# A change to a kernel

A Trainium2 kernel in raw Bass for eight cores. Each change is traced through the code before it is run; then its result is given, and at the end why.

## The inputs

The reference program's inputs, by name, type and shape, before any split over the cores:

~~~text
x: float32 [64, 64, 112, 112]
L0_conv_weight: float32 [64, 64]
L0_conv_bias: float32 [64]
L0_conv_offsets: int32 [64, 2]
L1_conv_weights: float32 [64, 8]
~~~

## The kernel

This version passes the check below. Lines that stand in the diff are not repeated here, as marked.

~~~python
from contextlib import ExitStack
import concourse.bass as bass
from concourse import mybir
import numpy as np
CORES = 8
P = 128
C = 64
BATCH, H, W = 64, 112, 112
IMAGES = BATCH // CORES
HALVES = P // C
IMAGE = C * H * W
SHARE = IMAGES * IMAGE
NORM_GROUPS = 32
MEMBERS = P // NORM_GROUPS
PAD = 3
HALO = -(-(PAD * W + PAD) // 64) * 64
BANK = 512
PAIRS = IMAGES // 2
PLANE = H * W
PIECE = 4 * W
PIECES = PLANE // PIECE
GROUP_PIECES = 2
GROUP = GROUP_PIECES * PIECE
GROUPS = PLANE // GROUP
CHUNK_GROUPS = 2
CHUNK = CHUNK_GROUPS * GROUP
CHUNK_PIECES = CHUNK // PIECE
# ... lines 28 to 48 stand in the diff
IDENTITY, SAME_GROUP, FIRST_TAP = 0, P, 2 * P
PARITY = FIRST_TAP + TAP_COLUMNS
ROW_LIMIT = PARITY + HALVES
SIGNS = ROW_LIMIT + HALVES
W0_ROW = SIGNS + MEMBERS - 1
# ... lines 54 to 60 stand in the diff
    x_pairs = x[HALO:HALO + SHARE].rearrange("(n p f) -> n p f", n=PAIRS, p=P)
    x_elements = x.rearrange("(n o) -> n o", o=1)
    out_pairs = out.rearrange("b c h w -> (b c h w)").rearrange("(n p f) -> n p f", n=PAIRS, p=P)
    channel_offsets = offsets.rearrange("(c h) d -> c h d", h=HALVES)[:, 0, :]
    channel_parameters = parameters.rearrange("(c h) d -> c h d", h=HALVES)[:, 0, :]
    with ExitStack() as ctx:
        def sb(name, shape, dt=f32):
            return ctx.enter_context(nc.sbuf_tensor(name, shape, dt))
        def sem(name):
            return ctx.enter_context(nc.semaphore(name))
        pairs = [sb(f"pairs{b}", [P, PLANE]) for b in range(PAIR_BUFS)]
        shifted = [sb(f"shifted{j}", [P, CHUNK]) for j in range(CHUNKS)]
        square_out = sb("square_out", [P, GROUP])
        params = sb("params", [P, PARAMETERS])
        identity = sb("identity", [P, C])
        group_mean = sb("group_mean", [P, C])
        group_share = sb("group_share", [P, C])
        w0_unmoved = sb("w0_unmoved", [P, C])
        w0_moved = sb("w0_moved", [P, C])
        w1_blocks = sb("w1_blocks", [P, C])
        w0_plain = sb("w0_plain", [P, 2, C])
        w0_swapped = sb("w0_swapped", [P, 2, C])
# ... lines 83 to 89 stand in the diff
        moments = sb("moments", [P, 3])
# ... lines 91 to 97 stand in the diff
        offs_f = sb("offs_f", [P, 2])
        flat_shift = sb("flat_shift", [P, 1])
        unmoved = sb("unmoved", [P, 1])
        to_other = sb("to_other", [P, 1])
        gather_shift = sb("gather_shift", [P, 1])
        start = sb("start", [P, CHUNKS], i32)
        index = sb("index", [P, PAIRS, CHUNKS], i32)
# ... lines 105 to 113 stand in the diff
        starts_ready, index_ready, shifted_cleared = sem("starts_ready"), sem("index_ready"), sem("shifted_cleared")
        x_loaded = [[sem(f"x_loaded{b}_{j}") for j in range(CHUNKS)] for b in range(PAIR_BUFS)]
        stored = [[sem(f"stored{b}_{j}") for j in range(CHUNKS)] for b in range(PAIR_BUFS)]
# ... lines 117 to 131 stand in the diff
            return n // PAIR_BUFS + 1
        def chunk_span(j):
            return slice(j * CHUNK, (j + 1) * CHUNK)
        def pieces_of(t, g):
# ... lines 136 to 143 stand in the diff
        chains.append(("x1", PAIRS - 1))
        def x_chain(n):
            return chains.index(("x", n))
# ... lines 147 to 198 stand in the diff
            for j in range(CHUNKS):
                nc.gpsimd.memset(shifted[j][:], 0.0).then_inc(shifted_cleared, 1)
            pool.wait_ge(matrices_ready, 1)
            for j in range(TAPS):
                nc.gpsimd.tensor_scalar(w1_diagonals[:, j, :], identity[:], column(W1_ROW + j), 1.0,
                                        ALU.mult, ALU.mult).then_inc(w1_spread, 1)
            pool.wait_ge(shifted_cleared, CHUNKS)
            for n in range(PAIRS):
                pool.wait_ge(index_ready, n + 1)
                pool.wait_ge(x_loaded[n % PAIR_BUFS][GATHER_AFTER], 16 * pair_uses(n))
                for j in range(CHUNKS):
                    if n > 0:
                        pool.wait_ge(l0_filled, (n - 1) * GROUPS + (j + 1) * CHUNK_GROUPS)
                    nc.gpsimd.indirect_dma_start(
                        shifted[j][:], None, x_elements,
                        bass.IndirectOffsetOnAxis(ap=index[:, n, j:j + 1], axis=0),
                        bounds_check=SHARE + 2 * HALO - 1, oob_is_err=False).then_inc(gathered[j], 16)
        @block.scalar
        def _(act):
            def square(n, g):
                t = n * GROUPS + g
                act.wait_ge(l0_added, t + 1)
                if t > 0:
                    act.wait_ge(squares_summed, t)
# ... lines 223 to 235 stand in the diff
            def x1_root(n):
                act.wait_ge(variance_ready, x1_chain(n) + 1)
# ... lines 238 to 272 stand in the diff
            def then(ins):
                nonlocal steps
                steps += 1
                ins.then_inc(dve_step, 1)
                dve.wait_ge(dve_step, steps)
            V = nc.vector
            V.memset(to_other[LOW, :], float(C * PLANE))
            V.memset(to_other[HIGH, :], -float(C * PLANE))
            dve.wait_ge(offsets_loaded, 32)
            then(V.tensor_copy(offs_f[:], offs[:]))
            then(V.scalar_tensor_tensor(flat_shift[:], offs_f[:, 0:1], float(W), offs_f[:, 1:2], ALU.mult, ALU.add))
            then(V.tensor_scalar(unmoved[:], flat_shift[:], 0.0, None, ALU.is_equal))
            then(V.scalar_tensor_tensor(gather_shift[:], unmoved[:], SKIPPED, flat_shift[:], ALU.mult, ALU.add))
            then(V.tensor_tensor(gather_shift[:], gather_shift[:], to_other[:], ALU.add))
            dve.wait_ge(starts_ready, 1)
            for n in range(PAIRS):
                V.tensor_scalar(index[:, n, :], start[:], gather_shift[:], float(n * HALVES * IMAGE),
                                ALU.add, ALU.add).then_inc(index_ready, 1)
            dve.wait_ge(params_loaded, 32)
            V.tensor_scalar(identity[:], params[:, IDENTITY:IDENTITY + P:HALVES], 1.0, None, ALU.mult)
            V.tensor_scalar(group_mean[:], params[:, SAME_GROUP:SAME_GROUP + P:HALVES], 1 / HALVES, None, ALU.mult)
            V.tensor_scalar(group_share[:], params[:, SAME_GROUP:SAME_GROUP + P:HALVES], 1 / (HALVES * PLANE), None,
                            ALU.mult).then_inc(matrices_ready, 1)
            for side in range(2):
                for k in range(PAD):
                    past, op = ((0.0, ALU.is_lt), (float(PAD - 1), ALU.is_gt))[side]
                    V.tensor_scalar(row_mask[:, side, k:k + 1], offs_f[:, 0:1], float(k), past, ALU.add, op)
                    V.tensor_scalar(col_mask[:, side, k:k + 1], offs_f[:, 1:2], float(k), past, ALU.add, op)
            w0_rows = params[:, W0_ROW:W0_ROW + C]
            then(V.tensor_scalar(w0_unmoved[:], w0_rows, unmoved[:], None, ALU.mult))
            then(V.tensor_tensor(w0_moved[:], w0_rows, w0_unmoved[:], ALU.subtract))
            def piece_stats(n, k):
                if k % CHUNK_PIECES == 0:
                    dve.wait_ge(x_loaded[n % PAIR_BUFS][k // CHUNK_PIECES], 16 * pair_uses(n))
                return V.bn_stats(bn[:, k, :], pair(n)[:, k * PIECE:(k + 1) * PIECE])
            def x_moments():
                then(V.bn_aggr(moments[:, 0:2], bn[:].rearrange("p k s -> p (k s)")))
                V.tensor_scalar(moments[:, 2:3], column(SIGNS), moments[:, 0:1], None, ALU.mult) \
                    .then_inc(moments_ready, 1)
            def next_pieces(n, first, end):
                for k in range(first, end):
                    ins = piece_stats(n, k)
                    if k == PIECES - 1:
                        then(ins)
                        x_moments()
# ... lines 318 to 325 stand in the diff
                then(V.tensor_tensor(x_small[:, 0, :], stats[:, :, 2], stats[:, :, 2], ALU.mult))
                V.scalar_tensor_tensor(x_small[:, 1, :], x_small[:, 0, :], EPS, stats[:, :, 1], ALU.add, ALU.add) \
                    .then_inc(variance_ready, 1)
            def x_weights(n):
                s = x_small
                dve.wait_ge(root_ready, x_chain(n) + 1)
                then(V.reciprocal(s[:, 0, :], s[:, 2, :]))
                then(V.tensor_tensor(s[:, 3, :], s[:, 0, :], s[:, 1, :], ALU.mult))
                then(V.scalar_tensor_tensor(s[:, 4, :], s[:, 3, :], -0.5, s[:, 0, :], ALU.mult, ALU.mult))
                then(V.scalar_tensor_tensor(s[:, 5, :], s[:, 4, :], 1.5, s[:, 0, :], ALU.add, ALU.mult))
                V.scalar_tensor_tensor(w0_plain[:, n % 2, :], w0_unmoved[:], s[:, 5, 0:1], identity[:],
                                       ALU.mult, ALU.add)
                V.tensor_scalar(w0_swapped[:, n % 2, :], w0_moved[:], s[:, 5, 1:2], None, ALU.mult) \
# ... lines 339 to 347 stand in the diff
                V.reduce_sum(x1_totals[:], x1_sums[:, n % 2, :, :], AX).then_inc(moments_ready, 1)
# ... lines 349 to 355 stand in the diff
                V.tensor_scalar(s[:, 1:2], s[:, 4:5], -1.0, EPS, ALU.mult, ALU.add).then_inc(variance_ready, 1)
            def x1_weights(n):
                s = x1_small
                dve.wait_ge(root_ready, x1_chain(n) + 1)
                then(V.reciprocal(s[:, 0:1], s[:, 2:3]))
                then(V.scalar_tensor_tensor(s[:, 3:4], s[:, 0:1], s[:, 1:2], s[:, 0:1], ALU.mult, ALU.mult))
                then(V.tensor_scalar(s[:, 4:5], s[:, 3:4], -0.5, 1.5, ALU.mult, ALU.add))
                then(V.tensor_tensor(s[:, 5:6], s[:, 0:1], s[:, 4:5], ALU.mult))
                V.scalar_tensor_tensor(w1_scaled[:, n % 2, :], w1_blocks[:], s[:, 5:6], identity[:],
# ... lines 365 to 372 stand in the diff
                for side, at in ((0, 0), (1, CHUNKS - 1)):
                    if j == at:
                        first = side * (CHUNK - PAD * W)
                        outer = shifted[j][:, first:first + PAD * W].rearrange("p (h w) -> p h w", w=W)
                        then(V.copy_predicated(outer, row_mask[:, side, :].unsqueeze(2).to_broadcast([P, PAD, W]),
                                               mean.to_broadcast([P, PAD, W])))
                columns = bass.AP(tensor=shifted[j], offset=0,
                                  ap=[[CHUNK, P], [W, CHUNK_ROWS], [W - PAD, 2], [1, PAD]])
                V.copy_predicated(
                    columns, col_mask[:].unsqueeze(1).to_broadcast([P, CHUNK_ROWS, 2, PAD]),
                    mean.unsqueeze(3).to_broadcast([P, CHUNK_ROWS, 2, PAD])).then_inc(edges_fixed, 1)
# ... lines 384 to 397 stand in the diff
            x_bias(0)
            edge(0, 1)
            for n in range(PAIRS):
# ... lines 401 to 410 stand in the diff
                    if n > 1:
                        if g == 0:
                            x1_moments(n - 1)
                        if g == 1:
                            x1_variance(n - 1)
                        if g == 2:
                            x1_weights(n - 1)
                        if g == 3:
                            x1_bias(n - 1)
# ... lines 420 to 428 stand in the diff
                    taken += STATS_BETWEEN[0]
                    x1_variance(0)
                    next_pieces(1, taken, taken + STATS_BETWEEN[1])
                    taken += STATS_BETWEEN[1]
                    dve.wait_ge(w1_taken, 1)
                    x1_weights(0)
                    x1_bias(0)
                    next_pieces(1, taken, PIECES)
                    x_variance(1)
                    edge(1, 0)
                    x_weights(1)
                    x_bias(1)
                    edge(1, 1)
            x1_moments(PAIRS - 1)
# ... lines 443 to 586 stand in the diff
    same_group = np.kron(np.eye(NORM_GROUPS), np.ones((MEMBERS, MEMBERS)))
    first_tap = (partition // HALVES * TAP_STRIDE * HALVES + half)[:, None]
    taps = (np.arange(TAP_COLUMNS)[None, :] - (TAPS - 1) * HALVES - first_tap) % P == 0
    parity = np.stack([half == 0, half == 1], axis=1)
    far = 4 * H
    limits = np.stack([np.where(half == 0, 0, -far), np.where(half == 1, PAD - 1, far)], axis=1)
    signs = np.array([[1, 1, -1, -1], [1, -1, 1, -1], [1, -1, -1, 1]])[:, member].T
    return np.concatenate([np.eye(P), same_group, taps, parity, limits, signs], axis=1).astype(np.float32)
def kernel(**inputs):
    import concourse.bacc as bacc
    from concourse.bass_utils import run_bass_kernel_spmd
    nc = bacc.Bacc("TRN2", target_bir_lowering=False, num_devices=CORES)
    w0, w1, b0, offsets = (np.repeat(np.asarray(inputs[name]), HALVES, axis=0) for name in
                           ("L0_conv_weight", "L1_conv_weights", "L0_conv_bias", "L0_conv_offsets"))
    shared = {"in_offsets": offsets,
              "in_parameters": np.concatenate([_constants(), w0, w1, b0[:, None]], axis=1)}
    x = np.ascontiguousarray(inputs["x"]).reshape(-1)
    around = np.zeros(HALO, x.dtype)
    x = np.concatenate([around, x, around])
    per_core = [{"in_x": x[c * SHARE:(c + 1) * SHARE + 2 * HALO], **shared}
                for c in range(CORES)]
    args = [nc.dram_tensor(name, a.shape, mybir.dt.from_np(a.dtype), kind="ExternalInput").ap()
            for name, a in per_core[0].items()]
    out = nc.dram_tensor("out", (IMAGES, C, H, W), mybir.dt.float32, kind="ExternalOutput").ap()
    build(nc, *args, out)
    results = run_bass_kernel_spmd(nc, per_core, core_ids=list(range(CORES))).results
    return np.concatenate([r["out"] for r in results])
~~~

## The check

Each version is built for the chip and then run in the instruction-level simulator with its race detector on. The run must end, and the outputs must be finite and agree with the reference within bounds. A version can fail by a data race, a semaphore race, a deadlock, NaN or inf, wrong values, a read of memory that it has not written, or a refusal by the build. The simulator fills memory that was never written with NaN and refuses most reads of bytes that still belong to an earlier tile.

## Change 1, to the kernel above

~~~diff
--- before.py
+++ after.py
@@ -28,21 +28,21 @@
 CHUNK_ROWS = CHUNK // W
 CHUNKS = PLANE // CHUNK
 PAIR_BUFS = 3
-SLOTS = 3
+L0_SLOTS, L1_BANKS = 2, 3
 LOW, HIGH = slice(0, C), slice(C, P)
-LAYER1_AFTER = [(0,) * 14, (1,) * 11 + (0,) * 3, (0,) * 3 + (1,) * 11, (1,) * 14]
-LAYER1_BETWEEN = 3
-STATS_AFTER = [(0, 0, 0, 0, 2, 2, 0, 0, 2, 2, 0, 0, 2, 2), (2, 2, 2, 2, 2, 2, 2, 2, 3, 3, 3, 3, 0, 0),
-               (2, 2, 2, 2, 2, 2, 2, 2, 3, 3, 3, 3, 0, 0), (0,) * 14]
+DUOS_AFTER = [(0,) * 7, (0, 1, 0, 1, 0, 1, 0), (1,) * 7, (1,) * 7]
+DUOS_BETWEEN = 2
+STATS_AFTER = [(0, 0, 0, 0, 2, 2, 0, 0, 2, 2, 0, 0, 2, 2), (2, 2, 2, 3, 3, 3, 3, 3, 3, 4, 0, 0, 0, 0),
+               (2, 2, 2, 3, 3, 3, 3, 3, 3, 4, 0, 0, 0, 0), (0,) * 14]
 STATS_BETWEEN = (4, 4)
 GATHER_AFTER = 4
 LOADS_AFTER = 3
-LAST_STATS_AFTER = 1
+STORES_AHEAD = 2
 EPS = 1e-5
 SKIPPED = float(1 << 25)
 assert PLANE % CHUNK == 0 and PIECE <= BANK and IMAGES * IMAGE + 2 * HALO < 1 << 24
 assert all(sum(pieces) == PIECES for pieces in STATS_AFTER[1:-1])
-assert sum(sum(counts) for counts in LAYER1_AFTER) + LAYER1_BETWEEN <= PAIRS * GROUPS
+assert CHUNK_GROUPS == 2 and sum(sum(duos) for duos in DUOS_AFTER) + DUOS_BETWEEN == (PAIRS - 1) * CHUNKS - 2
 TAPS = 8
 TAP_STRIDE = TAPS // 2
 TAP_COLUMNS = P + (TAPS - 1) * HALVES
@@ -54,7 +54,7 @@
 W1_ROW = W0_ROW + C
 BIAS = W1_ROW + TAPS
 PARAMETERS = BIAS + 1
-SWAPPED_MEAN, GROUP_BIAS, SWAPPED_STATS = 3, 4, 8
+PLAIN_STATS, SWAPPED_STATS, PLAIN_MEAN, SWAPPED_MEAN, GROUP_BIAS = 0, 4, 8, 9, 10
 def build(nc, x, offsets, parameters, out):
     f32, i32 = mybir.dt.float32, mybir.dt.int32
     ALU, ACT, AX = mybir.AluOpType, mybir.ActivationFunctionType, mybir.AxisListType.X
@@ -83,7 +83,7 @@
         w1_scaled = sb("w1_scaled", [P, 2, C])
         minus_bias0 = sb("minus_bias0", [P, 2, 1])
         bias_and_mean = sb("bias_and_mean", [P, 1])
-        bias1 = sb("bias1", [P, 2, 1])
+        bias1 = sb("bias1", [P, 2, 2])
         shift_guess = sb("shift_guess", [P, 2, 1])
         group_bias = sb("group_bias", [P, 1])
         bn = sb("bn", [P, PIECES, 6])
@@ -91,7 +91,7 @@
         x1_sums = sb("x1_sums", [P, 2, 2, GROUPS])
         x1_totals = sb("x1_totals", [P, 2])
         x_stats = sb("x_stats", [P, 2, 2, 3])
-        x1_stats = sb("x1_stats", [P, 2])
+        x1_stats = sb("x1_stats", [P, 3])
         x_small = sb("x_small", [P, 6, 2])
         x1_small = sb("x1_small", [P, 6])
         offs = sb("offs", [P, 2], i32)
@@ -105,9 +105,9 @@
         col_mask = sb("col_mask", [P, 2, PAD], i32)
         row_mask = sb("row_mask", [P, 2, PAD], i32)
         w1_diagonals = pairs[PAIR_BUFS - 1][:, 0:TAPS * C].rearrange("p (j c) -> p j c", j=TAPS)
-        slots = [ctx.enter_context(nc.psum_tensor(f"slot{s}", [P, GROUP_PIECES, BANK], f32)) for s in range(SLOTS)]
-        stats_ps = ctx.enter_context(nc.psum_tensor("stats_ps", [P, BANK], f32))
-        mean_ps = ctx.enter_context(nc.psum_tensor("mean_ps", [P, BANK], f32))
+        slots = [ctx.enter_context(nc.psum_tensor(f"slot{s}", [P, GROUP_PIECES, BANK], f32)) for s in range(L0_SLOTS)]
+        l1_banks = [ctx.enter_context(nc.psum_tensor(f"l1_bank{b}", [P, BANK], f32)) for b in range(L1_BANKS)]
+        small_ps = ctx.enter_context(nc.psum_tensor("small_ps", [P, BANK], f32))
         params_loaded, offsets_loaded = sem("params_loaded"), sem("offsets_loaded")
         matrices_ready, w1_spread, w1_placed = sem("matrices_ready"), sem("w1_spread"), sem("w1_placed")
         w1_taken = sem("w1_taken")
@@ -117,15 +117,17 @@
         gathered = [sem(f"gathered{j}") for j in range(CHUNKS)]
         edges_fixed = sem("edges_fixed")
         x_summed, l0_filled, l1_filled = sem("x_summed"), sem("l0_filled"), sem("l1_filled")
-        l0_added, l1_evacuated = sem("l0_added"), sem("l1_evacuated")
+        l0_added, l1_evacuated, l1_added = sem("l0_added"), sem("l1_evacuated"), sem("l1_added")
         squares_summed = sem("squares_summed")
-        moments_ready, stats_ready = sem("moments_ready"), sem("stats_ready")
+        moments_ready, plain_stats, stats_ready = sem("moments_ready"), sem("plain_stats"), sem("stats_ready")
+        plain_mean = sem("plain_mean")
         variance_ready, root_ready = sem("variance_ready"), sem("root_ready")
         weights_ready, mean_ready, bias_ready = sem("weights_ready"), sem("mean_ready"), sem("bias_ready")
         dve_step = sem("dve_step")
         def column(at):
             return params[:, at:at + 1]
         bias_in = column(BIAS)
+        STORE = 3 * 16
         def pair(n):
             return pairs[n % PAIR_BUFS]
         def pair_uses(n):
@@ -136,8 +138,8 @@
             return t[:, g * GROUP:(g + 1) * GROUP].rearrange("p (b c) -> p b c", b=GROUP_PIECES)
         def shifted_pieces(g):
             return pieces_of(shifted[g // CHUNK_GROUPS], g % CHUNK_GROUPS)
-        def products_in(slot):
-            return slots[slot][:, :, 0:PIECE]
+        def slot_of(t):
+            return slots[t % L0_SLOTS][:, :, 0:PIECE]
         chains = [("x", 0), ("x1", 0), ("x", 1)]
         for n in range(2, PAIRS):
             chains += [("x", n), ("x1", n - 1)]
@@ -147,52 +149,67 @@
         def x1_chain(n):
             return chains.index(("x1", n))
         TOTAL = PAIRS * GROUPS
-        following = {}
-        order, done = [], 0
-        for n in range(PAIRS):
-            for g in range(GROUPS):
-                count = LAYER1_AFTER[n][g]
-                following[n, g] = range(done, done + count)
-                order += [(0, n * GROUPS + g)] + [(1, t) for t in following[n, g]]
-                done += count
-            if n == 0:
-                between = range(LAYER1_BETWEEN)
-                order += [(1, t) for t in between]
-                done = LAYER1_BETWEEN
-        rest = range(done, TOTAL)
-        order += [(1, t) for t in rest]
-        place = {item: k for k, item in enumerate(order)}
-        def slot_of(layer, t):
-            return place[layer, t] % SLOTS
+        duo_after, first = {}, DUOS_BETWEEN
+        for n in range(1, PAIRS):
+            for i in range(CHUNKS):
+                if DUOS_AFTER[n][i]:
+                    duo_after[n, 2 * i] = first
+                    first += 1
+        between, leftover, last = range(DUOS_BETWEEN), range(first, TOTAL // 2 - CHUNKS), range(TOTAL // 2 - CHUNKS,
+                                                                                                TOTAL // 2)
+        piece_order = []
+        for d in range(TOTAL // 2):
+            steps = ((0, 0), (0, 1), (1, 0), (1, 1)) if d in duo_after.values() else ((0, 0), (1, 0), (0, 1), (1, 1))
+            piece_order += [(2 * d + side, k) for side, k in steps]
+        place = {piece: q for q, piece in enumerate(piece_order)}
+        def taken_by_vector(t):
+            return t >= TOTAL - GROUPS and t % 2 == 1
+        def evacuations(q):
+            by_vector = sum(taken_by_vector(t) for t, k in piece_order[:q])
+            return q - by_vector, by_vector
+        def bank_of(t, k):
+            return l1_banks[place[t, k] % L1_BANKS][:, 0:PIECE]
+        def piece_of(n, g, k):
+            return pieces_of(pair(n), g)[:, k, :]
         block = ctx.enter_context(nc.Block())
         @block.sync
         def _(sp):
             def load(n, j):
                 if n >= PAIR_BUFS:
-                    sp.wait_ge(stored[n % PAIR_BUFS][j], 16 * pair_uses(n - PAIR_BUFS))
+                    sp.wait_ge(stored[n % PAIR_BUFS][j], STORE * pair_uses(n - PAIR_BUFS))
                 elif n == PAIR_BUFS - 1 and j == 0:
                     sp.wait_ge(w1_placed, 1)
                 sp.dma_start(pair(n)[:, chunk_span(j)], x_pairs[n, :, chunk_span(j)]) \
                     .then_inc(x_loaded[n % PAIR_BUFS][j], 16)
             def store(n, j):
-                sp.wait_ge(l1_evacuated, n * GROUPS + (j + 1) * CHUNK_GROUPS)
-                sp.dma_start(out_pairs[n, :, chunk_span(j)], pair(n)[:, chunk_span(j)]) \
-                    .then_inc(stored[n % PAIR_BUFS][j], 16)
+                by_scalar, by_vector = evacuations(2 * GROUP_PIECES * (n * CHUNKS + j + 1))
+                sp.wait_ge(l1_evacuated, by_scalar)
+                if by_vector:
+                    sp.wait_ge(l1_added, by_vector)
+                plain, swapped = (slice(g * GROUP, (g + 1) * GROUP) for g in (2 * j, 2 * j + 1))
+                done = stored[n % PAIR_BUFS][j]
+                sp.dma_start(out_pairs[n, :, plain], pair(n)[:, plain]).then_inc(done, 16)
+                sp.dma_start(out_pairs[n, LOW, swapped], pair(n)[HIGH, swapped]).then_inc(done, 16)
+                sp.dma_start(out_pairs[n, HIGH, swapped], pair(n)[LOW, swapped]).then_inc(done, 16)
+            for rows in (LOW, HIGH):
+                sp.dma_start(params[rows, :], channel_parameters).then_inc(params_loaded, 16)
             for n in range(PAIR_BUFS):
                 if n == 1:
                     sp.wait_ge(gathered[LOADS_AFTER], 16)
                 for j in range(CHUNKS):
                     load(n, j)
             for n in range(PAIR_BUFS, PAIRS):
-                for j in range(CHUNKS):
-                    store(n - PAIR_BUFS, j)
-                    load(n, j)
+                for j in range(CHUNKS + STORES_AHEAD):
+                    if j < CHUNKS:
+                        store(n - PAIR_BUFS, j)
+                    if j >= STORES_AHEAD:
+                        load(n, j - STORES_AHEAD)
             for n in range(PAIRS - PAIR_BUFS, PAIRS):
                 for j in range(CHUNKS):
                     store(n, j)
             for b in range(PAIR_BUFS):
                 for j in range(CHUNKS):
-                    sp.wait_ge(stored[b][j], 16 * len(range(b, PAIRS, PAIR_BUFS)))
+                    sp.wait_ge(stored[b][j], STORE * len(range(b, PAIRS, PAIR_BUFS)))
         @block.gpsimd
         def _(pool):
             nc.gpsimd.iota(start[:], [[CHUNK, CHUNKS]], base=HALO, channel_multiplier=PLANE).then_inc(starts_ready, 1)
@@ -223,13 +240,17 @@
                 nc.scalar.activation(pieces_of(square_out, 0), pieces_of(pair(n), g), ACT.Square,
                                      bias=shift_guess[:, n % 2, :],
                                      accum_out=x1_sums[:, n % 2, 1, g:g + 1]).then_inc(squares_summed, 1)
-            def layer1(t):
+            def layer1(t, k):
                 n, g = divmod(t, GROUPS)
-                if g == 0:
+                if g == 0 and k == 0:
                     act.wait_ge(bias_ready, x1_chain(n) + 1)
-                act.wait_ge(l1_filled, t + 1)
-                nc.scalar.activation(pieces_of(pair(n), g), products_in(slot_of(1, t)), ACT.Identity,
-                                     bias=bias1[:, n % 2, :]).then_inc(l1_evacuated, 1)
+                act.wait_ge(l1_filled, place[t, k] + 1)
+                nc.scalar.activation(piece_of(n, g, k), bank_of(t, k), ACT.Identity,
+                                     bias=bias1[:, n % 2, t % 2:t % 2 + 1]).then_inc(l1_evacuated, 1)
+            def duo(d):
+                for t, k in piece_order[4 * d:4 * d + 4]:
+                    if not taken_by_vector(t):
+                        layer1(t, k)
             def x_root(n):
                 act.wait_ge(variance_ready, x_chain(n) + 1)
                 nc.scalar.activation(x_small[:, 2, :], x_small[:, 1, :], ACT.Sqrt).then_inc(root_ready, 1)
@@ -238,35 +259,36 @@
                 nc.scalar.activation(x1_small[:, 2:3], x1_small[:, 1:2], ACT.Sqrt).then_inc(root_ready, 1)
             for rows in (LOW, HIGH):
                 act.dma_start(offs[rows, :], channel_offsets).then_inc(offsets_loaded, 16)
-            for rows in (LOW, HIGH):
-                act.dma_start(params[rows, :], channel_parameters).then_inc(params_loaded, 16)
             act.wait_ge(w1_placed, 1)
-            nc.scalar.activation(w1_blocks[:], mean_ps[:, 0:C], ACT.Identity).then_inc(w1_taken, 1)
+            nc.scalar.activation(w1_blocks[:], slots[0][:, 0, 0:C], ACT.Identity).then_inc(w1_taken, 1)
             x_root(0)
             for n in range(PAIRS):
                 for g in range(GROUPS):
-                    if g == 2 and n > 1:
-                        x1_root(n - 1)
-                    if g == GROUPS - 1 and 0 < n < PAIRS - 1:
-                        x_root(n + 1)
                     if g > 0:
                         square(n, g - 1)
                     elif n > 1:
                         square(n - 1, GROUPS - 1)
-                    for t in following[n, g]:
-                        layer1(t)
+                    if g == 2 and n > 1:
+                        x1_root(n - 1)
+                    if g == 11 and 0 < n < PAIRS - 1:
+                        x_root(n + 1)
+                    at, side = g - g % 2, g % 2
+                    if (n, at) in duo_after:
+                        for k in range(GROUP_PIECES):
+                            layer1(2 * duo_after[n, at] + side, k)
                 if n == 0:
                     square(0, GROUPS - 1)
                     x1_root(0)
-                    for t in between:
-                        if t == LAYER1_BETWEEN - 1:
-                            x_root(1)
-                        layer1(t)
+                    for d in between:
+                        duo(d)
+                    x_root(1)
             square(PAIRS - 1, GROUPS - 1)
-            for t in rest:
-                if t == TOTAL - GROUPS:
+            for d in leftover:
+                if d == leftover[-1]:
                     x1_root(PAIRS - 1)
-                layer1(t)
+                duo(d)
+            for d in last:
+                duo(d)
         @block.vector
         def _(dve):
             steps = 0
@@ -318,8 +340,8 @@
             def x_variance(n):
                 stats = x_stats[:, n % 2, :, :]
                 dve.wait_ge(stats_ready, x_chain(n) + 1)
-                V.tensor_copy(stats[:, 0, :], stats_ps[:, 0:3])
-                then(V.tensor_copy(stats[:, 1, :], mean_ps[:, SWAPPED_STATS:SWAPPED_STATS + 3]))
+                V.tensor_copy(stats[:, 0, :], small_ps[:, PLAIN_STATS:PLAIN_STATS + 3])
+                then(V.tensor_copy(stats[:, 1, :], small_ps[:, SWAPPED_STATS:SWAPPED_STATS + 3]))
                 V.scalar_tensor_tensor(shift_guess[:, n % 2, :], stats[:, 0, 0:1], -1.0, group_bias[:],
                                        ALU.mult, ALU.subtract)
                 V.tensor_tensor(bias_and_mean[:], bias_in, stats[:, 0, 0:1], ALU.add)
@@ -339,9 +361,8 @@
                     .then_inc(weights_ready, 1)
             def x_bias(n):
                 dve.wait_ge(mean_ready, x_chain(n) + 1)
-                V.scalar_tensor_tensor(minus_bias0[:, n % 2, :], mean_ps[:, 0:1],
-                                       stats_ps[:, SWAPPED_MEAN:SWAPPED_MEAN + 1], bias_and_mean[:],
-                                       ALU.add, ALU.subtract).then_inc(bias_ready, 1)
+                V.tensor_tensor(minus_bias0[:, n % 2, :], small_ps[:, PLAIN_MEAN:PLAIN_MEAN + 1], bias_and_mean[:],
+                                ALU.subtract).then_inc(bias_ready, 1)
                 dve.wait_ge(bias_ready, x_chain(n) + 1)
             def x1_moments(n):
                 dve.wait_ge(squares_summed, (n + 1) * GROUPS)
@@ -349,7 +370,8 @@
             def x1_variance(n):
                 s = x1_small
                 dve.wait_ge(stats_ready, x1_chain(n) + 1)
-                then(V.tensor_copy(x1_stats[:], stats_ps[:, 0:2]))
+                V.tensor_copy(x1_stats[:, 2:3], small_ps[:, SWAPPED_STATS:SWAPPED_STATS + 1])
+                then(V.tensor_copy(x1_stats[:, 0:2], small_ps[:, PLAIN_STATS:PLAIN_STATS + 2]))
                 then(V.tensor_tensor(s[:, 0:1], x1_stats[:, 0:1], shift_guess[:, n % 2, :], ALU.add))
                 then(V.scalar_tensor_tensor(s[:, 4:5], s[:, 0:1], s[:, 0:1], x1_stats[:, 1:2],
                                             ALU.mult, ALU.subtract))
@@ -365,8 +387,10 @@
                                        ALU.mult, ALU.add).then_inc(weights_ready, 1)
             def x1_bias(n):
                 dve.wait_ge(mean_ready, x1_chain(n) + 1)
-                V.tensor_tensor(bias1[:, n % 2, :], x1_stats[:, 0:1], mean_ps[:, 0:1], ALU.subtract) \
-                    .then_inc(bias_ready, 1)
+                V.tensor_tensor(bias1[:, n % 2, 0:1], x1_stats[:, 0:1], small_ps[:, PLAIN_MEAN:PLAIN_MEAN + 1],
+                                ALU.subtract)
+                V.tensor_tensor(bias1[:, n % 2, 1:2], x1_stats[:, 2:3], small_ps[:, SWAPPED_MEAN:SWAPPED_MEAN + 1],
+                                ALU.subtract).then_inc(bias_ready, 1)
             def edge(n, j):
                 dve.wait_ge(gathered[j], 16 * (n + 1))
                 mean = x_stats[:, n % 2, 1, 0:1].unsqueeze(2)
@@ -384,14 +408,19 @@
             def layer0(n, g):
                 t = n * GROUPS + g
                 dve.wait_ge(l0_filled, t + 1)
-                V.tensor_scalar(pieces_of(pair(n), g), products_in(slot_of(0, t)), minus_bias0[:, n % 2, :], None,
+                V.tensor_scalar(pieces_of(pair(n), g), slot_of(t), minus_bias0[:, n % 2, :], None,
                                 ALU.subtract, ALU.add, accum_out=x1_sums[:, n % 2, 0, g:g + 1]).then_inc(l0_added, 1)
+            def layer1(t, k):
+                n, g = divmod(t, GROUPS)
+                dve.wait_ge(l1_filled, place[t, k] + 1)
+                V.tensor_scalar(piece_of(n, g, k), bank_of(t, k), bias1[:, n % 2, 1:2], None,
+                                ALU.add).then_inc(l1_added, 1)
             for k in range(PIECES):
                 ins = piece_stats(0, k)
             then(ins)
             x_moments()
             dve.wait_ge(stats_ready, 1)
-            then(V.tensor_copy(group_bias[:], stats_ps[:, GROUP_BIAS:GROUP_BIAS + 1]))
+            then(V.tensor_copy(group_bias[:], small_ps[:, GROUP_BIAS:GROUP_BIAS + 1]))
             x_variance(0)
             x_weights(0)
             edge(0, 0)
@@ -401,10 +430,6 @@
                 has_next = n + 1 < PAIRS
                 taken = 0
                 for g in range(GROUPS):
-                    if g == GROUPS - 1 and n > 0 and has_next:
-                        x_variance(n + 1)
-                        edge(n + 1, 0)
-                        x_weights(n + 1)
                     layer0(n, g)
                     if g % CHUNK_GROUPS == 0 and 2 <= g // CHUNK_GROUPS + 2 < CHUNKS:
                         edge(n, g // CHUNK_GROUPS + 2)
@@ -420,9 +445,16 @@
                     if has_next:
                         next_pieces(n + 1, taken, taken + STATS_AFTER[n][g])
                         taken += STATS_AFTER[n][g]
-                        if g == GROUPS - 1 and n > 0:
-                            x_bias(n + 1)
-                            edge(n + 1, 1)
+                        if n > 0:
+                            if g == 10:
+                                x_variance(n + 1)
+                            if g == 11:
+                                x_weights(n + 1)
+                                edge(n + 1, 0)
+                            if g == 12:
+                                x_bias(n + 1)
+                            if g == GROUPS - 1:
+                                edge(n + 1, 1)
                 if n == 0:
                     x1_moments(0)
                     next_pieces(1, taken, taken + STATS_BETWEEN[0])
@@ -443,144 +475,171 @@
             x1_variance(PAIRS - 1)
             x1_weights(PAIRS - 1)
             x1_bias(PAIRS - 1)
+            dve.wait_ge(bias_ready, x1_chain(PAIRS - 1) + 1)
+            for t, k in piece_order:
+                if taken_by_vector(t):
+                    layer1(t, k)
         @block.tensor
         def _(pe):
-            waiting = None
-            def slot_free(layer, t):
-                before = place[layer, t] - SLOTS
-                if before >= 0:
-                    used_by, number = order[before]
-                    pe.wait_ge(l1_evacuated if used_by else l0_added, number + 1)
+            beside = None
             def from_shifted(t, k):
                 n, g = divmod(t, GROUPS)
                 if k == 0:
                     if g % CHUNK_GROUPS == 0:
                         pe.wait_ge(edges_fixed, n * CHUNKS + g // CHUNK_GROUPS + 1)
                     pe.wait_ge(x_summed, t + 1)
-                into, weight = products_in(slot_of(0, t))[:, k, :], w0_swapped[:, n % 2, :]
+                into, weight = slot_of(t)[:, k, :], w0_swapped[:, n % 2, :]
                 piece = shifted_pieces(g)[:, k, :]
                 nc.tensor.matmul(into[HIGH, :], weight[LOW, :], piece[LOW, :], start=False, stop=True)
                 ins = nc.tensor.matmul(into[LOW, :], weight[HIGH, :], piece[HIGH, :], start=False, stop=True)
                 if k == GROUP_PIECES - 1:
                     ins.then_inc(l0_filled, 1)
+            def layer1(t, k):
+                n, g = divmod(t, GROUPS)
+                if g == 0 and k == 0:
+                    pe.wait_ge(weights_ready, x1_chain(n) + 1)
+                if place[t, k] >= L1_BANKS:
+                    by_scalar, by_vector = evacuations(place[t, k] - L1_BANKS + 1)
+                    pe.wait_ge(l1_evacuated, by_scalar)
+                    if by_vector:
+                        pe.wait_ge(l1_added, by_vector)
+                into, weight, piece = bank_of(t, k), w1_scaled[:, n % 2, :], piece_of(n, g, k)
+                to_low, to_high = (LOW, HIGH) if t % 2 == 0 else (HIGH, LOW)
+                nc.tensor.matmul(into[to_low, :], weight[LOW, :], piece[LOW, :], start=True, stop=True)
+                nc.tensor.matmul(into[to_high, :], weight[HIGH, :], piece[HIGH, :], start=True, stop=True) \
+                    .then_inc(l1_filled, 1)
+            def in_swapped_tiles(k):
+                if beside is not None:
+                    work, t = beside
+                    work(t, k)
             def layer0(n, g):
-                nonlocal waiting
+                nonlocal beside
                 t = n * GROUPS + g
                 if g == 0:
                     pe.wait_ge(weights_ready, x_chain(n) + 1)
-                slot_free(0, t)
+                if t >= L0_SLOTS:
+                    pe.wait_ge(l0_added, t - L0_SLOTS + 1)
                 weight = w0_plain[:, n % 2, :]
                 for k in range(GROUP_PIECES):
-                    into, piece = products_in(slot_of(0, t))[:, k, :], pieces_of(pair(n), g)[:, k, :]
+                    into, piece = slot_of(t)[:, k, :], piece_of(n, g, k)
                     nc.tensor.matmul(into[LOW, :], weight[LOW, :], piece[LOW, :], start=True, stop=False)
                     ins = nc.tensor.matmul(into[HIGH, :], weight[HIGH, :], piece[HIGH, :], start=True, stop=False)
                     if k == GROUP_PIECES - 1:
                         ins.then_inc(x_summed, 1)
-                    if waiting is not None:
-                        from_shifted(waiting, k)
-                waiting = t
-            def layer1(t):
-                nonlocal waiting
-                n, g = divmod(t, GROUPS)
-                if g == 0:
-                    pe.wait_ge(weights_ready, x1_chain(n) + 1)
-                slot_free(1, t)
-                weight = w1_scaled[:, n % 2, :]
+                    in_swapped_tiles(k)
+                beside = from_shifted, t
+            def duo_behind(d):
+                nonlocal beside
                 for k in range(GROUP_PIECES):
-                    into, piece = products_in(slot_of(1, t))[:, k, :], pieces_of(pair(n), g)[:, k, :]
-                    nc.tensor.matmul(into[LOW, :], weight[LOW, :], piece[LOW, :], start=True, stop=True)
-                    ins = nc.tensor.matmul(into[HIGH, :], weight[HIGH, :], piece[HIGH, :], start=True, stop=True)
-                    if k == GROUP_PIECES - 1:
-                        ins.then_inc(l1_filled, 1)
-                    if waiting is not None:
-                        from_shifted(waiting, k)
-                waiting = None
+                    layer1(2 * d, k)
+                    in_swapped_tiles(k)
+                beside = layer1, 2 * d + 1
+            def duo(d):
+                for t, k in piece_order[4 * d:4 * d + 4]:
+                    layer1(t, k)
             def finish_layer0():
-                nonlocal waiting
-                if waiting is not None:
-                    for k in range(GROUP_PIECES):
-                        from_shifted(waiting, k)
-                waiting = None
+                nonlocal beside
+                for k in range(GROUP_PIECES):
+                    in_swapped_tiles(k)
+                beside = None
             def x_group_stats(n):
                 number = x_chain(n)
                 pe.wait_ge(moments_ready, number + 1)
                 if number > 0:
                     pe.wait_ge(bias_ready, number)
-                else:
-                    pe.wait_ge(w1_taken, 1)
-                swapped = mean_ps[:, SWAPPED_STATS:SWAPPED_STATS + 3]
+                for rows in (LOW, HIGH):
+                    ins = nc.tensor.matmul(small_ps[rows, PLAIN_STATS:PLAIN_STATS + 3], group_mean[rows, :],
+                                           moments[rows, :], start=True, stop=True)
+                ins.then_inc(plain_stats, 1)
+                pe.wait_ge(plain_stats, number + 1)
                 for rows, others in ((LOW, HIGH), (HIGH, LOW)):
-                    nc.tensor.matmul(stats_ps[rows, 0:3], group_mean[rows, :], moments[rows, :], start=True, stop=True)
-                    ins = nc.tensor.matmul(swapped[others, :], group_mean[rows, :], moments[rows, :],
-                                           start=True, stop=True)
+                    ins = nc.tensor.matmul(small_ps[others, SWAPPED_STATS:SWAPPED_STATS + 3], group_mean[rows, :],
+                                           moments[rows, :], start=True, stop=True)
                 ins.then_inc(stats_ready, 1)
             def x1_group_stats(n):
                 number = x1_chain(n)
                 pe.wait_ge(moments_ready, number + 1)
                 pe.wait_ge(bias_ready, number)
                 for rows in (LOW, HIGH):
-                    ins = nc.tensor.matmul(stats_ps[rows, 0:2], group_share[rows, :], x1_totals[rows, :],
-                                           start=True, stop=True)
+                    ins = nc.tensor.matmul(small_ps[rows, PLAIN_STATS:PLAIN_STATS + 2], group_share[rows, :],
+                                           x1_totals[rows, :], start=True, stop=True)
+                ins.then_inc(plain_stats, 1)
+                pe.wait_ge(plain_stats, number + 1)
+                for rows, others in ((LOW, HIGH), (HIGH, LOW)):
+                    ins = nc.tensor.matmul(small_ps[others, SWAPPED_STATS:SWAPPED_STATS + 1], group_share[rows, :],
+                                           x1_totals[rows, 0:1], start=True, stop=True)
                 ins.then_inc(stats_ready, 1)
             def x_mean_product(n):
-                pe.wait_ge(weights_ready, x_chain(n) + 1)
+                number = x_chain(n)
+                pe.wait_ge(weights_ready, number + 1)
                 mean = x_stats[:, n % 2, :, 0]
+                at = slice(PLAIN_MEAN, PLAIN_MEAN + 1)
+                for rows in (LOW, HIGH):
+                    ins = nc.tensor.matmul(small_ps[rows, at], w0_plain[rows, n % 2, :], mean[rows, 0:1],
+                                           start=True, stop=False)
+                ins.then_inc(plain_mean, 1)
+                pe.wait_ge(plain_mean, number + 1)
                 for rows, others in ((LOW, HIGH), (HIGH, LOW)):
-                    nc.tensor.matmul(mean_ps[rows, 0:1], w0_plain[rows, n % 2, :], mean[rows, 0:1],
-                                     start=True, stop=True)
-                    ins = nc.tensor.matmul(stats_ps[others, SWAPPED_MEAN:SWAPPED_MEAN + 1],
-                                           w0_swapped[rows, n % 2, :], mean[rows, 1:2], start=True, stop=True)
+                    ins = nc.tensor.matmul(small_ps[others, at], w0_swapped[rows, n % 2, :], mean[rows, 1:2],
+                                           start=False, stop=True)
                 ins.then_inc(mean_ready, 1)
             def x1_mean_product(n):
-                pe.wait_ge(weights_ready, x1_chain(n) + 1)
+                number = x1_chain(n)
+                pe.wait_ge(weights_ready, number + 1)
                 for rows in (LOW, HIGH):
-                    ins = nc.tensor.matmul(mean_ps[rows, 0:1], w1_scaled[rows, n % 2, :], x1_stats[rows, 0:1],
-                                           start=True, stop=True)
+                    ins = nc.tensor.matmul(small_ps[rows, PLAIN_MEAN:PLAIN_MEAN + 1], w1_scaled[rows, n % 2, :],
+                                           x1_stats[rows, 0:1], start=True, stop=True)
+                ins.then_inc(plain_mean, 1)
+                pe.wait_ge(plain_mean, number + 1)
+                for rows, others in ((LOW, HIGH), (HIGH, LOW)):
+                    ins = nc.tensor.matmul(small_ps[others, SWAPPED_MEAN:SWAPPED_MEAN + 1], w1_scaled[rows, n % 2, :],
+                                           x1_stats[rows, 0:1], start=True, stop=True)
                 ins.then_inc(mean_ready, 1)
             pe.wait_ge(matrices_ready, 1)
             pe.wait_ge(params_loaded, 32)
             for rows in (LOW, HIGH):
-                nc.tensor.matmul(stats_ps[rows, GROUP_BIAS:GROUP_BIAS + 1], group_mean[rows, :], bias_in[rows, :],
+                nc.tensor.matmul(small_ps[rows, GROUP_BIAS:GROUP_BIAS + 1], group_mean[rows, :], bias_in[rows, :],
                                  start=True, stop=True)
             pe.wait_ge(w1_spread, TAPS)
             for j in range(TAPS):
                 at = FIRST_TAP + (TAPS - 1 - j) * HALVES
                 for rows in (LOW, HIGH):
-                    ins = nc.tensor.matmul(mean_ps[rows, 0:C], params[rows, at:at + P:HALVES], w1_diagonals[rows, j, :],
+                    ins = nc.tensor.matmul(slots[0][rows, 0, 0:C], params[rows, at:at + P:HALVES], w1_diagonals[rows, j, :],
                                            start=j == 0, stop=j == TAPS - 1)
             ins.then_inc(w1_placed, 1)
             x_group_stats(0)
             x_mean_product(0)
+            pe.wait_ge(w1_taken, 1)
             for n in range(PAIRS):
                 for g in range(GROUPS):
                     layer0(n, g)
                     if n > 1:
-                        if g == 1:
+                        if g == 2:
                             x1_group_stats(n - 1)
-                        if g == 3:
+                        if g == 4:
                             x1_mean_product(n - 1)
-                    for t in following[n, g]:
-                        layer1(t)
-                    if g == GROUPS - 1:
-                        finish_layer0()
-                    if 0 < n < PAIRS - 1 and g == GROUPS - 1:
-                        x_mean_product(n + 1)
-                    if 0 < n < PAIRS - 1 and g == GROUPS - 2:
-                        x_group_stats(n + 1)
+                    if 0 < n < PAIRS - 1:
+                        if g == 11:
+                            x_group_stats(n + 1)
+                        if g == GROUPS - 1:
+                            x_mean_product(n + 1)
+                    if (n, g) in duo_after:
+                        duo_behind(duo_after[n, g])
+                finish_layer0()
                 if n == 0:
                     x1_group_stats(0)
                     x1_mean_product(0)
-                    for t in between:
-                        layer1(t)
-                        if t == LAYER1_BETWEEN - 2:
-                            x_group_stats(1)
+                    for d in between:
+                        duo(d)
+                    x_group_stats(1)
                     x_mean_product(1)
-            for t in rest:
-                layer1(t)
-                if t == rest[0] + LAST_STATS_AFTER:
+            for d in leftover:
+                duo(d)
+                if d == leftover[0]:
                     x1_group_stats(PAIRS - 1)
-                if t == TOTAL - GROUPS:
-                    x1_mean_product(PAIRS - 1)
+            x1_mean_product(PAIRS - 1)
+            for d in last:
+                duo(d)
 def _constants():
     partition = np.arange(P)
     half, member = partition % HALVES, partition % MEMBERS
~~~

### Trace

1. The diff in order.
- Constants: `L0_SLOTS, L1_BANKS = 2, 3`, new duo and stats schedules, `STORES_AHEAD = 2`, new column numbers.
- Allocations: `bias1` [P,2,2], `x1_stats` [P,3], two slots, `l1_banks`, `small_ps` replacing `stats_ps`/`mean_ps`.
- Semaphores `l1_added`, `plain_stats`, `plain_mean`; `STORE = 48`.
- Build tables: `duo_after`, `piece_order`, `place`, `evacuations`.
- SP: params loads moved here, three DMAs per store, stores two chunks ahead of loads.
- ACT: evacuation per piece, new order.
- DVE: reads of `small_ps`, next-image chain at g 10 to 13, `layer1` for odd groups of the last image.
- PE: `beside` scheme, swapped layer-1 tiles, staged small matmuls.

2. Sizes. PIECE=448, PIECES=28, GROUPS=14, CHUNKS=7, PAIRS=4. Duos 0+3+7+7=17, plus 2, is 19 = 3·7−2, so the assert holds. Each inner STATS row sums 6+18+4=28. PSUM is 2·2+3+1=8 banks. SBUF: pairs 150528, shifted 50176, square_out 3584, params 478·4=1912, six matrices 1536, three doubled ones 1536, bn 672, x1_sums 224: 210168. Small tensors add about 450 bytes, against about 208 KiB usable; growth is 12 bytes. It fits.

3. Tables. `duo_after`: n=1 gives g=2,6,10 duos 2,3,4; n=2 gives duos 5–11; n=3 gives 12–18. `leftover` is 19,20 and `last` 21–27. Duos 0,1 and 19–27 interleave sides; 2–18 run side 0 then side 1. PE issues `duo_behind` side 0 at even g, side 1 within the next `layer0`; ACT takes side 0 at g, side 1 at g+1. Both match `piece_order`, so `l1_filled >= place+1` names the right piece.

4. Can three banks lock? Piece q waits for evacuation of q−3. Duo 6 at (2,2): (12,0) is q=24 and needs q=21, (10,1), taken by ACT at (2,0). (12,1) needs q=22, (11,0), taken at ACT (2,1) after `square(2,0)`, whose `l0_added` follows `from_shifted(28)` inside `duo_behind(5)`. In `layer0(2,3)`, (13,1) needs q=24, taken at ACT (2,2) after `x1_root(1)`. That root needs `x1_variance(1)`, needing `x1_group_stats(1)`, which PE issues at g=2 before duo 6. No cycle.

5. Next-image chain at n=2. Stats finish at g=9, so `moments_ready` precedes `x_variance(3)` at g=10. PE reaches `x_group_stats(3)` after `layer0(2,11)`, which waits only for `l0_added` of (2,9); its side pieces need q=39 and q=40, the latter taken by ACT at (2,10). `x_root(3)` follows `square(2,10)`, already added. DVE's `layer0(2,11)` needs `from_shifted(39)`, issued in `layer0(2,12)`, which needs only (2,10) added. `x_bias(3)` at g=12 needs `x_mean_product(3)`, issued after `layer0(2,13)`, needing (2,11) added. All are reachable; n=1 has the same shape with fewer duos.

6. Do loads starve the stats? `load(3, j)` comes after `store(0, j+2)`. Chunk 4 of pair 3 is first read at (2,6), pieces 15–17; its load follows `store(0,6)`, duo 6, evacuated at ACT (2,2) and (2,3). Chunk 3 at (2,5) needs duo 5, taken at (2,0) and (2,1). The gather for n=3 waits for chunk 4, before `edge(3,0)` at (2,11). Closed.

7. `stored` takes three increments of 16. The Trainium skill's DMA page warns that shared semaphores are ambiguous at partial counts; here the wait is 48, all three full. The second set starts only after SP passed that wait, and the final wait is 96 for buffer 0.

8. Swapped layer 1. For odd t, `to_low, to_high = HIGH, LOW`, so LOW results sit in HIGH rows. The store sends `pair(n)[HIGH, swapped]` to `out_pairs[n, LOW, swapped]` and the reverse. Bias column 1 is swapped mean minus swapped product, both written to `others`. Signs match column 0.

9. Row-tile collisions. The skill's PSUM page says different row tiles may not write one bank × quadrant together. In `small_ps`, plain writes go LOW→LOW and HIGH→HIGH; swapped ones follow `pe.wait_ge(plain_stats, number + 1)` or `plain_mean`. Each chain increments each once, and x and x1 numbers are one sequence 0–7. Plain after swapped waits for `weights_ready` or `bias_ready`, behind DVE's reads. Slots use `x_summed` before swapped accumulation; layer-1 banks hold one kind per use and are reused after evacuation.

10. Accumulation in `x_mean_product`: plain `start=True` sets column 9 in all four quadrants, and `start=False` swapped writes add. No clearing matmul lies between. Clears by later starts touch bits, not data, so `GROUP_BIAS` column 10 survives until copied after `stats_ready`. `x_bias` then subtracts `bias_and_mean` from the full sum, with one PSUM input.

11. `slots[0]` holds the w1 blocks; ACT reads after `w1_placed`, and PE has `pe.wait_ge(w1_taken, 1)` before the first `layer0`. The dropped `w1_taken` wait in `x_group_stats(0)` guarded a bank now separate. Params loaded from SP still meet `params_loaded >= 32` on DVE and PE; Pool is behind `matrices_ready`.

12. Double buffers. `x1_bias(2)` writes `bias1[:,0]` at (3,3); image 0's ACT readers ended at (2,3), before the `square(2,13)` counted in `x1_moments(2)`. `x1_weights(3)` follows duo 13's matmuls, ended in `layer0(3,3)`. `x_variance(3)` at (2,10) rewrites `shift_guess[:,1]` and `x_stats[:,1]`, last used by image 1's squares, x1 chain and edges, all finished by (2,1).

13. Tail. PE: duo 19, `x1_group_stats(3)`, duo 20, `x1_mean_product(3)`, then `last`. ACT: `square(3,13)`, duo 19, `x1_root(3)`, duo 20. During the root PE may fill three banks and pause, but stats were already issued. DVE waits for `bias_ready` 8, then takes odd pieces. For q=84.. order (42,0),(43,0),(42,1),(43,1): the first with a vector dependence is q=88, needing pieces through 85, so scalar 85 and vector 1. ACT and DVE each run their own share in order. Stores wait for both counts.

14. In-place writes follow `l1_filled`, placed on the second matmul; the TensorE page says matmuls complete in program order. Vector's writes over square's inputs are behind `squares_summed` 56.

15. No fault stands. The riskiest access is the swapped write into the shared `small_ps` bank, closed by `pe.wait_ge(plain_mean, number + 1)` and the chain waits. The forecast is that the version will pass.

Verdict before the run: it passes the check (chance of passing: 88 in 100).

### Result

The version passed the check. It also gave the right result on a Trainium2 chip.

## Why change 1 passed

A near version failed with a data race:

~~~text
RaceCondition: Single-core race (core 0)
READ(bias1) without proper synchronization with prior op WRITE(bias1) which is DVE instruction #345, but this READ is only synchronized with DVE instructions through #343.
Prior Instruction I-1324 : DVE TensorTensor out=[dt.float32@bias1_set+3:[[4, 128], [1, 1]]] in=[dt.float32@x1_stats_set+2:[[3, 128], [1, 1]], dt.float32@small_ps_set+9:[[512, 128], [1, 1]]] op=AluOpType.subtract  update:S[bias_ready]++1
[cut]
~~~

From that version to this one:

~~~diff
--- before.py
+++ after.py
@@ -476,4 +476,5 @@
             x1_weights(PAIRS - 1)
             x1_bias(PAIRS - 1)
+            dve.wait_ge(bias_ready, x1_chain(PAIRS - 1) + 1)
             for t, k in piece_order:
                 if taken_by_vector(t):
~~~

The weakest spot is new: vector both writes and reads `bias1`. `x1_bias(PAIRS - 1)` ends by writing `bias1[:, n % 2, 1:2]` with `.then_inc(bias_ready, 1)`, and the next vector work is `layer1`, which takes `bias1[:, n % 2, 1:2]` as its scalar. In the passing version `dve.wait_ge(bias_ready, x1_chain(PAIRS - 1) + 1)`, a wait for 8, stands between them.

The near version lacks only that line. Its message names the write: DVE #345, `bias1_set+3`, updating `bias_ready`. Offset 3 is column 1 of the odd pairs' half of `bias1`, here written for pair 3. The unsynchronized READ is likely `layer1(43, 0)`; the operand is cut. Being synchronized only through #343 fits `l1_filled`: the tensor engine's matmuls wait for `weights_ready`, not `bias_ready`. Scalar's own `bias_ready` wait comes before (42, 0), place 84, but place 85 needs only evacuations through place 82, so it carries no order to this read.

The rule is the Trainium skill's VectorE page: the DRAIN does not make a same-engine read-after-write safe, and a `[P,1]` value used as the next op's scalar operand was read stale on trn2. The detector applies the same demand. A chip run of the near version: not run.

The trace in hindsight. Step 13 decided it with "DVE waits for bias_ready 8, then takes odd pieces": `x1_chain(3)` is 7, so 8 is right. It did not name the vector's own read after write that this wait closes; step 15 put the main risk in `small_ps` instead, where the shown runs report no fault.

Step 10 is false in "plain `start=True` sets column 9": `PLAIN_MEAN` is 8, and 9 is `SWAPPED_MEAN`, as the message's `small_ps_set+9` agrees. Its conclusion holds at column 8.

Step 2's "about 450 bytes" is loose: the printed small tensors sum to 412, and the fit holds. The other counts recompute as written. The pass settles, for the simulator, that the slot waits of steps 4 and 5 do not deadlock. Nothing shown says that the simulator tests the row-tile collisions of step 9; for those there is the chip run, which gave the right result.

To carry over. When a change makes the vector engine consume a `[P,1]` scalar that it wrote itself just before, look for a wait on the increment of that write or of a later vector compute instruction (not of a trailing nop), or an explicit drain; a wait on another engine's semaphore counts only if that engine had waited, directly or through another engine, for such an increment.
